# A change to a kernel

A Trainium2 kernel in raw Bass. Each change is traced through the code before it is run; then its result is given, and at the end why.

## The inputs

The reference program's inputs, by name, type and shape:

~~~text
L0_attn_x: float32 [2, 4096, 512]
L0_attn_time_maa_x: float32 [512]
L0_attn_time_maa: float32 [4, 1, 1, 512]
L0_attn_maa_w1: float32 [128, 512]
L0_attn_maa_w2: float32 [4, 32, 512]
L0_attn_decay_w1: float32 [64, 512]
L0_attn_decay_w2: float32 [64, 512]
L0_attn_aaa_w1: float32 [16, 512]
L0_attn_aaa_w2: float32 [16, 512]
L0_attn_kkk_w1: float32 [16, 512]
L0_attn_kkk_w2: float32 [16, 512]
L0_attn_gate_w1: float32 [128, 512]
L0_attn_gate_w2: float32 [128, 512]
L0_attn_ma_w1: float32 [16, 512]
L0_attn_ma_w2: float32 [16, 512]
L0_attn_mk_w1: float32 [16, 512]
L0_attn_mk_w2: float32 [16, 512]
L0_attn_time_decay: float32 [512]
L0_attn_time_faaaa: float32 [512]
L0_attn_time_aaaaa: float32 [512]
L0_attn_time_misc_a: float32 [512]
L0_attn_time_misc_k: float32 [512]
L0_attn_Wr: float32 [512, 512]
L0_attn_Wk: float32 [512, 512]
L0_attn_Wv: float32 [512, 512]
L0_attn_Wo: float32 [512, 512]
L0_attn_ln_w: float32 [512]
L0_attn_ln_b: float32 [512]
L0_ffn_weight_q: int8 [512, 512]
L0_ffn_weight_scale: float32 [512]
L0_ffn_bias: float32 [512]
~~~

## The kernel

This version passes the check below. Parts that the changes do not touch are left out, as marked.

~~~python
from contextlib import ExitStack
import concourse.bass as bass
from concourse import mybir
F32 = mybir.dt.float32
BF16 = mybir.dt.bfloat16
I32 = mybir.dt.int32
ALU = mybir.AluOpType
ACT = mybir.ActivationFunctionType
AX = mybir.AxisListType
P = 128
HS = 32
CHUNK = 32
HALF = CHUNK // 2
TB = 64
# ... lines 15 to 24 left out
def count(i, per_tile, k):
    return i * per_tile + k
def rwkv_ffn_kernel(nc, a, out):
    B, T, C = a["x"].shape
    KB = C // P
    QH = P // HS
# ... lines 31 to 33 left out
    TOK = B * TB
    W = KB * TOK
    NT = T // TB
    assert TOK == P and W == 512 and C % P == 0
    with ExitStack() as ctx:
# ... lines 39 to 46 left out
        w_maa2 = sb("w_maa2", [P, 4, C])
# ... lines 48 to 50 left out
        w2 = sb("w2", [P, 5, C])
        DEC, AAA, MA, KKK, MK = range(5)
        w_gate2 = sb("w_gate2", [P, C])
# ... lines 54 to 58 left out
        ident32 = sb("ident32", [P, HS])
        faaaa_T = sb("faaaa_T", [P, KB, HS])
# ... lines 61 to 75 left out
        mix = sb("mix", [P, KB, B, TB])
        lo = sb("lo", [P, TOK])
        XWA, XK, XV, XRG = range(4)
        xm = [sb(f"xm_{n}", [P, KB, B, TB]) for n in ("wa", "k", "v", "rg")]
        hid = [sb(f"hid_{n}", [P, TOK]) for n in ("wa", "k", "g")]
# ... lines 81 to 90 left out
        r_raw = sb("r_raw", [P, G, CHUNK])
        val = sb("val", [P, W])
        aq = sb("aq", [P, G, 2, CHUNK])
        bt, kt = sb("bt", [P, G, CHUNK]), sb("kt", [P, G, CHUNK])
        spare = w_ffn_int[:].rearrange("p k n two -> p (k n two)").bitcast(F32)
        spare_used = [0]
        def in_spare(groups):
            lo_, hi_ = spare_used[0], spare_used[0] + groups * HS
            assert hi_ <= KB * C * 2
            spare_used[0] = hi_
            return spare[:, lo_:hi_].rearrange("p (g t) -> p g t", t=HS)
        plast = sb("plast", [P, G])
        vT = sb("vT", [P, G, HS])
        bl, kl = in_spare(G), in_spare(G)
        vT_raw = in_spare(G)
        v_sum = sb("v_sum", [P, G])
        qk = in_spare(G)
        qkT = sb("qkT", [P, G, HS])
        rk = sb("rk", [P, G])
        pm = sb("pm", [P, G, 3, CHUNK])
        km = sb("km", [P, G, 3, CHUNK])
        mt = sb("mt", [P, G, CHUNK])
        pt = in_spare(G)
        pw = sb("pw", [P, G, 3, HALF])
        px = pm[:, :, 0, :]
        tx = sb("tx", [P, G, CHUNK])
        te = in_spare(G)
        rhs_sb = sb("rhs_sb", [P, GS, HS])
        u_sb = sb("u_sb", [P, GS, HS])
        state = [sb(f"state{n}", [P, GS, HS]) for n in range(2)]
        s_old = in_spare(GS)
        s_new = in_spare(GS)
        gate = sb("gate", [P, W])
        rkv = sb("rkv", [P, W])
        xres = sb("xres", [P, C])
        y_sb, yc, ysq = sb("y_sb", [P, W]), sb("yc", [P, W]), sb("ysq", [P, W])
        gn_var = sb("gn_var", [P, G])
        gn_rstd = sb("gn_rstd", [P, W])
        bn2, mv2, rs2 = sb("bn2", [P, 6]), sb("mv2", [P, 2]), sb("rs2", [P, 2])
        x2n = sb("x2n", [P, C])
        qs = sb("qs", [P, 3])
        q_bf = sb("q_bf", [P, C], BF16)
        qT = sb("qT", [P, KB, TOK], BF16)
        x2b = sb("x2b", [P, C])
# ... lines 135 to 141 stand in the diff
                             "pool_const", "const_done", "masks_done", "ffn_done"))
        pe_turns = sem("pe_turns")
        (p_xT, p_lo, p_xm, p_hid, p_hg, p_z, p_a, p_ma, p_mk, p_k, p_kkk, p_v, p_r) = (
            sem(f"p_{n}") for n in "xT lo xm hid hg z a ma mk k kkk v r".split())
        (v_st1, v_xn, v_xx, v_mix, v_xm, v_sigc, v_w, v_cum, v_kk, v_sqT, v_kss, v_ss, v_rn, v_kkn, v_a, v_b, v_k1,
         v_wm, v_k, v_q) = (
            sem(f"v_{n}") for n in
            "st1 xn xx mix xm sigc w cum kk sqT kss ss rn kkn a b k1 wm k q".split())
        (a_carry, a_xT, a_lo, a_hid, a_hg, a_z, a_sig, a_a, a_ma, a_mk, a_k, a_sq, a_lnsig, a_p, a_pinv,
         a_lnss, a_rn, a_ew, a_v, a_r) = (
            sem(f"a_{n}") for n in
            "carry xT lo hid hg z sig a ma mk k sq lnsig p pinv lnss rn ew v r".split())
        g_rs1, g_xm, g_k2, g_k3, g_k4, g_b0 = (sem(f"g_{n}") for n in "rs1 xm k2 k3 k4 b0".split())
        (p_sb, p_sk, p_p1, p_p2, p_p3, p_t3, p_t, p_rhs, p_u, p_s, p_g) = (
            sem(f"p_{n}") for n in "sb sk p1 p2 p3 t3 t rhs u s g".split())
        (v_pl, v_vraw, v_vsum, v_vT, v_qkT, v_rk, v_blT, v_klT, v_pm, v_mt, v_km, v_e, v_px, v_p1T, v_te1, v_t1,
         v_p2T, v_t2, v_p3T, v_te, v_t3, v_tx, v_teT, v_t, v_rhs, v_snew, v_state, v_rkv) = (
            sem(f"v_{n}") for n in
            ("pl vraw vsum vT qkT rk blT klT pm mt km e px p1T te1 t1 "
             "p2T t2 p3T te t3 tx teT t rhs snew state rkv").split())
        a_p1, a_p2, a_p3, a_u, a_y, a_g = (sem(f"a_{n}") for n in "p1 p2 p3 u y g".split())
        g_bl, g_kl, g_qk, g_qkf, g_rkv, g_pt, g_ps, g_t0, g_sold = (
            sem(f"g_{n}") for n in "bl kl qk qkf rkv pt ps t0 sold".split())
        p_o, p_qT, p_ffn = (sem(f"p_{n}") for n in "o qT ffn".split())
        (v_ysqT, v_yvar, v_yrs, v_z1, v_z2, v_yg, v_x2, v_st2, v_x2n, v_qs, v_q1, v_q2, v_ffn) = (
            sem(f"v_{n}") for n in "ysqT yvar yrs z1 z2 yg x2 st2 x2n qs q1 q2 ffn".split())
        a_ysq, a_lnv, a_rstd, a_qT = (sem(f"a_{n}") for n in "ysq lnv rstd qT".split())
        g_z3, g_rs2, g_x2b, g_out = (sem(f"g_{n}") for n in "z3 rs2 x2b out".split())
        x_tiles = a["x"].rearrange("b (n t) c -> n b t c", t=TB)
        out_tiles = out.rearrange("b (n t) c -> n b t c", t=TB)
        def rows(name):
            return a[name].rearrange("(k p) n -> p k n", p=P)
        R1 = a["decay_w1"].shape[1]
        R2 = a["aaa_w1"].shape[1]
        RG = a["maa_w2"].shape[1]
        LIN = 64
        assert R1 <= LIN and LIN + 2 * R2 <= ONE_ROW
        mix_loads = [(maa_x[:], a["time_maa_x"]), (maa[:], a["time_maa"]), (w_maa1[:], rows("maa_w1"))]
        mix_padded_loads = [(w_maa2[RG * g:RG * (g + 1), g, :], a["maa_w2"][g]) for g in range(4)] + [
            (w_hwa[:, :, 0:R1], rows("decay_w1")),
            (w_hwa[:, :, LIN:LIN + R2], rows("aaa_w1")),
            (w_hwa[:, :, LIN + R2:LIN + 2 * R2], rows("ma_w1")),
            (w_hk[:, :, 0:R2], rows("kkk_w1")),
            (w_hk[:, :, LIN:LIN + R2], rows("mk_w1")),
        ]
        project_loads = [
            (w_k[:], rows("Wk")),
            (w2[0:R1, DEC, :], a["decay_w2"]),
            (w2[LIN:LIN + R2, AAA, :], a["aaa_w2"]),
            (w2[LIN + R2:LIN + 2 * R2, MA, :], a["ma_w2"]),
            (w2[0:R2, KKK, :], a["kkk_w2"]),
            (w2[LIN:LIN + R2, MK, :], a["mk_w2"]),
            (w2[ONE_ROW:ONE_ROW + 1, DEC, :], a["time_decay"]),
            (w2[ONE_ROW:ONE_ROW + 1, AAA, :], a["time_aaaaa"]),
            (w2[ONE_ROW:ONE_ROW + 1, MA, :], a["time_misc_a"]),
            (w2[ONE_ROW:ONE_ROW + 1, MK, :], a["time_misc_k"]),
            (w_r[:], rows("Wr")), (w_v[:], rows("Wv")), (w_gate1[:], rows("gate_w1")),
        ]
        other_loads = [
            (w_gate2[:], a["gate_w2"]),
# ... lines 202 to 214 left out
        def quad(h):
            return slice(HS * h, HS * h + HS)
        def half(h):
            return slice(GH * h, GH * h + GH)
        def step_half(h):
            return slice(SH * h, SH * h + SH)
# ... lines 221 to 229 left out
        def solutions(bank):
            return bank[:, U_AT:].rearrange("p (g t) -> p g t", t=HS)
# ... lines 232 to 276 left out
        def _(pool):
# ... lines 278 to 285 left out
            def constants():
                pool.memset(w_maa2[:], 0.0).then_inc(zeroed, 1)
                pool.memset(w_hwa[:], 0.0).then_inc(zeroed, 1)
                pool.memset(w_hk[:], 0.0).then_inc(zeroed, 1)
                pool.memset(w2[:], 0.0).then_inc(zeroed, 1)
# ... lines 291 to 329 left out
            def mixed_inputs(i, first, last):
                for n in range(first, last + 1):
                    pool.wait_ge(v_xm, count(i, 4, n + 1))
                    add(xm[n][:], xm[n][:], xT[:, :, :, 1:]).then_inc(g_xm, 1)
            def key_gate(i):
# ... lines 335 to 337 left out
                pool.wait_ge(a_k, count(i, 1, 1))
# ... lines 339 to 363 left out
            def weighted_bonus(m):
                pool.wait_ge(v_qkT, count(m, 1, 1))
                by_block = qkT[:].rearrange("p (k n) t -> p k n t", k=KB)
                mul(by_block, by_block, faaaa_T[:].unsqueeze(2).to_broadcast([P, KB, B * NC, HS])).then_inc(g_qkf, 1)
            def bonus_values(m):
                pool.wait_ge(v_rk, count(m, 1, 1))
                mul(qkT[:], vT_raw, rk[:].unsqueeze(2).to_broadcast([P, G, HS])).then_inc(g_rkv, 1)
            def decayed_state(m, c, h):
                pool.wait_ge(v_state, count(m, STEPS, step(c, h)))
                s = step_half(h)
                pl = plast[:].rearrange("p (g c) -> p g c", c=NC)[:, s, c:c + 1].to_broadcast([P, SH, HS])
# ... lines 375 to 387 left out
            def tile_step(i, mix=True, project=True, solve=True, finish=True):
# ... lines 389 to 408 left out
                if mix:
                    mixed_inputs(j, XWA, XK)
                if finish:
                    norm2_rstd(n)
                if mix:
                    mixed_inputs(j, XV, XV)
# ... lines 415 to 419 left out
                if mix:
                    mixed_inputs(j, XRG, XRG)
# ... lines 422 to 437 left out
        def _(act):
            def run(out_, in_, func, **kw):
                return nc.scalar.activation(out_, in_, func, **kw)
            def front_transposed(i):
                act.wait_ge(g_xm, count(i, 4, 0))
                act.wait_ge(v_mix, count(i, 1, 0))
                run(xT[:, :, :, 0:1], xT[:, :, :, TB:TB + 1], ACT.Copy).then_inc(a_carry, 1)
                act.wait_ge(a_carry, count(i, 1, 1))
                act.wait_ge(p_xT, count(i, 1, 1))
                run(xT[:, :, :, 1:], fb[0][:].rearrange("p (k b t) -> p k b t", k=KB, b=B),
                    ACT.Copy).then_inc(a_xT, 1)
            def low_rank(i):
                act.wait_ge(p_lo, count(i, 1, 1))
                run(lo[:], fb[1][:, 0:TOK], ACT.Tanh).then_inc(a_lo, 1)
            def hidden(i, n):
                act.wait_ge(p_hid, count(i, 2, n + 1))
                bank = fb[n]
                run(hid[n][0:LIN, :], bank[0:LIN, 0:TOK], ACT.Tanh)
                run(hid[n][LIN:, :], bank[LIN:, 0:TOK], ACT.Identity, bias=one_row[LIN:, :]).then_inc(a_hid, 1)
            def gate_hidden(i):
                act.wait_ge(p_hg, count(i, 1, 1))
                run(hid[2][:], fb[1][:, 0:TOK], ACT.Tanh).then_inc(a_hg, 1)
            def keys(i):
                act.wait_ge(p_k, count(i, 1, 1))
                act.wait_ge(g_k4, count(i, 1, 0))
                run(kraw[:], fb[0][:], ACT.Copy).then_inc(a_k, 1)
            def decay_gate(i):
                act.wait_ge(p_z, count(i, 1, 1))
                run(z[:], fb[2][:], ACT.Copy).then_inc(a_z, 1)
                run(sig[:], fb[2][:], ACT.Sigmoid).then_inc(a_sig, 1)
            def squares(i):
                act.wait_ge(v_kk, count(i, 1, 1))
                act.wait_ge(v_sqT, count(i, 1, 0))
                run(sq[:], kk[:], ACT.Square).then_inc(a_sq, 1)
            def a_gate(i):
                act.wait_ge(p_a, count(i, 1, 1))
                act.wait_ge(v_b, count(i, 1, 0))
                run(ga[:], fb[0][:], ACT.Sigmoid).then_inc(a_a, 1)
            def ma_gate(i):
                act.wait_ge(p_ma, count(i, 1, 1))
                run(gma[:], fb[1][:], ACT.Sigmoid).then_inc(a_ma, 1)
            def mk_gate(i):
                act.wait_ge(p_mk, count(i, 1, 1))
                run(gmk[:], fb[0][:], ACT.Sigmoid).then_inc(a_mk, 1)
            def log_sigmoid(i):
                act.wait_ge(v_sigc, count(i, 1, 1))
                run(lnsig[:], lnsig[:], ACT.Ln).then_inc(a_lnsig, 1)
            def log_squares(i):
                act.wait_ge(v_ss, count(i, 1, 1))
                run(kss[:], kss[:], ACT.Ln, scale=SS_SCALE).then_inc(a_lnss, 1)
            def exponentials(i):
                act.wait_ge(a_lnss, count(i, 1, 1))
                run(kss[:], kss[:], ACT.Exp, scale=-0.5, bias=ss_shift[:]).then_inc(a_rn, 1)
                act.wait_ge(v_cum, count(i, 1, 1))
                run(pinv[:], cum[:], ACT.Exp, scale=-DECAY_SCALE).then_inc(a_pinv, 1)
                cum_c = cum[:].rearrange("p (g t) -> p g t", t=CHUNK)
                act.wait_ge(v_pl, count(i, 1, 0))
                run(pdec[:, :, 1:], cum_c, ACT.Exp, scale=DECAY_SCALE).then_inc(a_p, 1)
            def key_decay(i):
                act.wait_ge(v_wm, count(i, 1, 1))
                run(z[:], z[:], ACT.Exp).then_inc(a_ew, 1)
            def queries(i):
                act.wait_ge(p_r, count(i, 1, 1))
                act.wait_ge(v_q, count(i, 1, 0))
                run(r_raw[:], fb[1][:].rearrange("p (g t) -> p g t", t=CHUNK), ACT.Copy).then_inc(a_r, 1)
            def values(i):
                act.wait_ge(p_v, count(i, 1, 1))
                act.wait_ge(v_vraw, count(i, 1, 0))
                run(val[:], fb[2][:], ACT.Copy).then_inc(a_v, 1)
            def power(m, h, ready, done):
                act.wait_ge(ready, count(m, 2, h + 1))
                run(pw[:, half(h), 0, :], stacked(rb[h], 3)[:, :, 0, :], ACT.Copy).then_inc(done, 1)
            def power1(m, h):
                act.wait_ge(p_p1, count(m, 2, h + 1))
                act.wait_ge(g_t0, count(m, 2, h + 1))
                run(pw[:, half(h), 0, :], stacked(rb[h], 2)[:, :, 0, :], ACT.Copy).then_inc(a_p1, 1)
            def solution(m, c, h):
                act.wait_ge(p_u, count(m, STEPS, step(c, h)))
                run(u_sb[:, step_half(h)], solutions(step_bank(c, h)), ACT.Copy).then_inc(a_u, 1)
            def outputs(m, c, h):
                act.wait_ge(v_snew, count(m, STEPS, step(c, h)))
                act.wait_ge(v_z1, count(m, 1, 0))
                run(y_sb[:].rearrange("p (g c t) -> p g c t", c=NC, t=CHUNK)[:, step_half(h), c, :],
                    step_part(step_bank(c, h), OUT), ACT.Copy).then_inc(a_y, 1)
# ... lines 522 to 528 stand in the diff
                run(ysq[:], y_sb[:], ACT.Square).then_inc(a_ysq, 1)
            def log_variance(n):
                act.wait_ge(v_yvar, count(n, 1, 1))
                run(gn_var[:], gn_var[:], ACT.Ln, scale=1.0 / HS, bias=gn_eps[:]).then_inc(a_lnv, 1)
            def inverse_deviation(n):
                act.wait_ge(a_lnv, count(n, 1, 1))
                run(gn_var[:], gn_var[:], ACT.Exp, scale=-0.5).then_inc(a_rstd, 1)
            def quantised(n):
                act.wait_ge(p_qT, count(n, 1, 1))
                run(qT[:], ob[:].bitcast(BF16)[:, 0:W].rearrange("p (k t) -> p k t", k=KB),
                    ACT.Copy).then_inc(a_qT, 1)
            def tile_step(i, mix=True, project=True, solve=True, finish=True):
                j, m, n = i + 1, i - 1, i - 2
                if finish:
                    squared_heads(n)
                if project:
                    keys(i)
                    squares(i)
                    decay_gate(i)
                    a_gate(i)
                if project:
                    ma_gate(i)
                    mk_gate(i)
                if solve:
                    power1(m, 0)
                    power1(m, 1)
                if finish:
                    log_variance(n)
                if project:
                    log_sigmoid(i)
                if mix:
                    front_transposed(j)
                if solve:
                    power(m, 0, p_p2, a_p2)
                if project:
                    log_squares(i)
                if solve:
                    power(m, 1, p_p2, a_p2)
                if finish:
                    inverse_deviation(n)
                if solve:
                    power(m, 0, p_p3, a_p3)
                if project:
                    exponentials(i)
                if solve:
# ... lines 574 to 594 left out
                if finish:
                    quantised(n)
                if mix:
                    hidden(j, 1)
                if solve:
                    for h in range(2):
                        outputs(m, 1, h)
            act.wait_ge(const_done, 1)
            tile_step(-1, project=False, solve=False, finish=False)
            tile_step(0, solve=False, finish=False)
            act.wait_ge(ffn_done, 1)
            tile_step(1, finish=False)
            with act.Fori(2, NT - 1) as i:
                tile_step(i)
            tile_step(NT - 1, mix=False)
            tile_step(NT, mix=False, project=False)
            tile_step(NT + 1, mix=False, project=False, solve=False)
        @block.vector
        def _(dve):
            V = nc.vector
            def tt(out_, in0, in1, op):
                return V.tensor_tensor(out_, in0, in1, op)
            def by_chunk(t):
                return t[:].rearrange("p (g t) -> p g t", t=CHUNK)
            def norm_input(i):
                dve.wait_ge(x_loaded, count(i, 32, 32))
                V.bn_stats(bn1[:], xin[:]).then_inc(v_st1, 1)
                dve.wait_ge(v_st1, count(i, 3, 1))
                V.memset(rs1[:], 0.0)
                V.bn_aggr(mv1[:], bn1[:]).then_inc(v_st1, 1)
                dve.wait_ge(v_st1, count(i, 3, 2))
                V.tensor_scalar(rs1[:, 0:1], mv1[:, 1:2], LN_EPS, None, ALU.add).then_inc(v_st1, 1)
            def normalised(i):
                dve.wait_ge(g_rs1, count(i, 1, 1))
                dve.wait_ge(p_xT, count(i, 1, 0))
                V.tensor_scalar(xn[:], xin[:], mv1[:, 0:1], rs1[:, 1:2], ALU.subtract,
                                ALU.mult).then_inc(v_xn, 1)
            def shift_mix(i):
                dve.wait_ge(a_xT, count(i, 1, 1))
                tt(xx[:], xT[:, :, :, 0:TB], xT[:, :, :, 1:], ALU.subtract).then_inc(v_xx, 1)
                dve.wait_ge(v_xx, count(i, 1, 1))
                for k in range(KB):
                    ins = V.scalar_tensor_tensor(mix[:, k], xx[:, k], maa_x[:, k:k + 1], xT[:, k, :, 1:],
                                                 ALU.mult, ALU.add)
                ins.then_inc(v_mix, 1)
# ... lines 640 to 645 stand in the diff
                        ins = V.scalar_tensor_tensor(
                            xm[n][:, k], bank[:, k * TOK:(k + 1) * TOK].rearrange("p (b t) -> p b t", b=B),
                            maa[:, g, k:k + 1], xx[:, k], ALU.add, ALU.mult)
                    ins.then_inc(v_xm, 1)
            def removal_keys(i):
                dve.wait_ge(p_kkk, count(i, 1, 1))
                dve.wait_ge(a_k, count(i, 1, 1))
                tt(kk[:], fb[1][:], kraw[:], ALU.add).then_inc(v_kk, 1)
            def decay_sums(i):
                dve.wait_ge(a_sig, count(i, 1, 1))
                V.tensor_scalar(lnsig[:], sig[:], SIG_FLOOR, None, ALU.max).then_inc(v_sigc, 1)
                V.tensor_tensor_scan(cum[:], chunk_reset[:], sig[:], 0.0, ALU.mult, ALU.add).then_inc(v_cum, 1)
            def key_norm(i):
                dve.wait_ge(a_sq, count(i, 1, 1))
                V.transpose(by_chunk(rn), by_chunk(sq)).then_inc(v_sqT, 1)
                dve.wait_ge(v_sqT, count(i, 1, 1))
                V.tensor_reduce(kss[:], by_chunk(rn), AX.X, ALU.add).then_inc(v_kss, 1)
                dve.wait_ge(v_kss, count(i, 1, 1))
                V.tensor_scalar(kss[:], kss[:], KK_FLOOR, None, ALU.max).then_inc(v_ss, 1)
            def key_gate(i):
                dve.wait_ge(a_ma, count(i, 1, 1))
                dve.wait_ge(g_k4, count(i, 1, 0))
                V.scalar_tensor_tensor(kmod[:], gma[:], -1.0, ga[:], ALU.add, ALU.mult).then_inc(v_k1, 1)
            def key_decay(i):
                dve.wait_ge(a_lnsig, count(i, 1, 1))
                tt(z[:], z[:], lnsig[:], ALU.min).then_inc(v_w, 1)
                dve.wait_ge(v_w, count(i, 1, 1))
                dve.wait_ge(a_mk, count(i, 1, 1))
                V.scalar_tensor_tensor(z[:], z[:], -0.5, gmk[:], ALU.add, ALU.mult).then_inc(v_wm, 1)
            def removal_directions(i):
                dve.wait_ge(a_rn, count(i, 1, 1))
                V.transpose(by_chunk(rn), kss[:].unsqueeze(2).to_broadcast([P, G, CHUNK])).then_inc(v_rn, 1)
                dve.wait_ge(v_rn, count(i, 1, 1))
                tt(kk[:], kk[:], rn[:], ALU.mult).then_inc(v_kkn, 1)
            def undecayed(i):
                dve.wait_ge(g_b0, count(i, 1, 1))
                dve.wait_ge(a_pinv, count(i, 1, 1))
                V.scalar_tensor_tensor(bt[:], by_chunk(ga), -1.0, by_chunk(pinv), ALU.mult,
                                       ALU.mult).then_inc(v_b, 1)
                dve.wait_ge(g_k4, count(i, 1, 1))
                tt(kt[:], by_chunk(kmod), by_chunk(pinv), ALU.mult).then_inc(v_k, 1)
            def decayed(i):
                dve.wait_ge(v_kkn, count(i, 1, 1))
                dve.wait_ge(a_p, count(i, 1, 1))
                dve.wait_ge(p_rhs, count(i, STEPS, 0))
                tt(aq[:, :, 0, :], by_chunk(kk), pdec[:, :, 0:CHUNK], ALU.mult).then_inc(v_a, 1)
                dve.wait_ge(a_r, count(i, 1, 1))
# ... lines 693 to 696 left out
            def token_major_values(m):
# ... lines 698 to 702 left out
                V.scalar_tensor_tensor(vT[:], v_sum[:].unsqueeze(2).to_broadcast([P, G, HS]), -1.0 / HS, vT_raw,
# ... lines 704 to 782 left out
            def head_norm(n):
# ... lines 784 to 788 left out
                for k in range(KB):
                    c = slice(k * TOK, (k + 1) * TOK)
# ... lines 791 to 793 left out
            def gate_heads(n):
                dve.wait_ge(g_z3, count(n, 1, 1))
                dve.wait_ge(a_g, count(n, 1, 1))
                tt(yc[:], yc[:], gate[:], ALU.mult).then_inc(v_yg, 1)
# ... lines 798 to 826 left out
            def tile_step(i, mix=True, project=True, solve=True, finish=True):
# ... lines 828 to 837 left out
                if project:
                    removal_keys(i)
# ... lines 840 to 880 left out
                if mix:
                    mixed_inputs(j, XWA, XWA)
# ... lines 883 to 888 left out
                if mix:
                    mixed_inputs(j, XK, XK)
# ... lines 891 to 894 left out
                if mix:
                    mixed_inputs(j, XV, XV)
# ... lines 897 to 906 left out
                if mix:
                    mixed_inputs(j, XRG, XRG)
# ... lines 909 to 919 left out
            dve.wait_ge(loaded, LOADED)
            V.tensor_copy(w_ffn[:], w_ffn_int[:, :, :, 0]).then_inc(ffn_done, 1)
            dve.wait_ge(ffn_done, 1)
            V.memset(te, 0.0)
            V.transpose(faaaa_T[:], faaaa[:].unsqueeze(2).to_broadcast([P, KB, HS])).then_inc(ffn_done, 1)
            dve.wait_ge(masks_done, 1)
            tile_step(1, finish=False)
            with dve.Fori(2, NT - 1) as i:
                tile_step(i)
            tile_step(NT - 1, mix=False)
            tile_step(NT, mix=False, project=False)
            tile_step(NT + 1, mix=False, project=False, solve=False)
        @block.tensor
        def _(pe):
            mm = nc.tensor.matmul
            def full(bank, weights, x, blocks, n=TOK):
                for o in blocks:
                    for k in range(KB):
                        ins = mm(bank[:, o * n:(o + 1) * n], weights[:, k, o * P:(o + 1) * P],
                                 x[:, k].rearrange("p b t -> p (b t)"), start=(k == 0), stop=(k == KB - 1))
                return ins
            def second(bank, weights, hidden, blocks):
                for o in blocks:
                    ins = mm(bank[:, o * TOK:(o + 1) * TOK], weights[:, o * P:(o + 1) * P], hidden[:],
                             start=True, stop=True)
                return ins
            def systems(groups):
                return [(n, g, quad(h)) for n, g in groups for h in range(QH)]
            def half_systems(h):
                return systems([(n, GH * h + n) for n in range(GH)])
            def part_of(all_systems, part):
                size = len(all_systems) // 2
                return all_systems[part * size:(part + 1) * size]
            def step_systems(c, h):
                return systems([(j, (SH * h + j) * NC + c) for j in range(SH)])
            def hold():
                pe.sem_inc(pe_turns, 1)
            def transposed_input(i):
                pe.wait_ge(v_xn, count(i, 1, 1))
                pe.wait_ge(a_mk, count(i, 1, 0))
                for k in range(KB):
                    ins = nc.tensor.transpose(fb[0][:, k * TOK:(k + 1) * TOK], xn[:, k * P:(k + 1) * P], ident[:])
                ins.then_inc(p_xT, 1)
            def low_rank(i):
# ... lines 964 to 984 stand in the diff
            def keys(i, blocks):
                if blocks[0] == 0:
                    pe.wait_ge(a_hid, count(i, 2, 1))
                    pe.wait_ge(g_xm, count(i, 4, XK + 1))
# ... lines 989 to 1012 stand in the diff
                ins = second(fb[1], w2[:, MA, :], hid[0], blocks)
                if blocks[-1] == KB - 1:
                    ins.then_inc(p_ma, 1)
            def mk_gate(i, blocks):
                if blocks[0] == 0:
                    pe.wait_ge(a_a, count(i, 1, 1))
                ins = second(fb[0], w2[:, MK, :], hid[1], blocks)
                if blocks[-1] == KB - 1:
                    ins.then_inc(p_mk, 1)
            def queries(i, blocks):
                if blocks[0] == 0:
                    pe.wait_ge(g_xm, count(i, 4, XRG + 1))
                    pe.wait_ge(a_ma, count(i, 1, 1))
                ins = full(fb[1], w_r, xm[XRG], blocks)
                if blocks[-1] == KB - 1:
# ... lines 1028 to 1033 stand in the diff
                    pe.wait_ge(g_xm, count(i, 4, XV + 1))
                    pe.wait_ge(a_sig, count(i, 1, 1))
                ins = full(fb[2], w_v, xm[XV], blocks)
                if blocks[-1] == KB - 1:
                    ins.then_inc(p_v, 1)
# ... lines 1039 to 1045 stand in the diff
                for n, g, q in part_of(half_systems(h), part):
                    ins = mm(bank[q, 64 * n:64 * n + 64], keys_[q, g, :],
                             aq[q, g].rearrange("p j t -> p (j t)"), start=True, stop=True)
                return ins
            def scores_b(m, h, part):
                if h == 0 and part == 0:
                    pe.wait_ge(v_q, count(m, 1, 1))
                    pe.wait_ge(a_y, count(m, STEPS, 0))
                    hold()
                ins = scores(rb[h], h, part, bt)
                if part == 1:
                    ins.then_inc(p_sb, 1)
            def scores_k(m, h, part):
                if h == 0 and part == 0:
                    pe.wait_ge(v_k, count(m, 1, 1))
                    hold()
                ins = scores(rb[2 + h], h, part, kt)
                if part == 1:
                    ins.then_inc(p_sk, 1)
            def power1(m, h, part):
                if part == 0:
                    pe.wait_ge(g_pt, count(m, 2, h + 1))
                    pe.wait_ge(g_ps, count(m, 2, h + 1))
                    hold()
                for n, g, q in part_of(half_systems(h), part):
                    ins = mm(rb[h][q, CHUNK * n:CHUNK * (n + 1)], pt[q, g, :],
                             pw[q, g, 0:2].rearrange("p j t -> p (j t)"), start=True, stop=True)
                if part == 1:
                    ins.then_inc(p_p1, 1)
            def square_and_apply(m, h, part, transposed, sums, done):
                if part == 0:
                    pe.wait_ge(transposed, count(m, 2, h + 1))
                    pe.wait_ge(sums, count(m, 2, h + 1))
                    hold()
                for n, g, q in part_of(half_systems(h), part):
                    ins = mm(rb[h][q, 3 * HALF * n:3 * HALF * (n + 1)], pt[q, g, :],
                             pw[q, g].rearrange("p j t -> p (j t)"), start=True, stop=True)
                if part == 1:
                    ins.then_inc(done, 1)
            def power2(m, h, part):
                if part == 0:
                    pe.wait_ge(g_t0, count(m, 2, h + 1))
                square_and_apply(m, h, part, v_p1T, v_te1, p_p2)
            def power3(m, h, part):
                square_and_apply(m, h, part, v_p2T, v_t1, p_p3)
            def half_inverse(m, h, part):
# ... lines 1092 to 1095 left out
                for n, g, q in part_of(half_systems(h), part):
                    ins = mm(rb[h][q, CHUNK * n:CHUNK * (n + 1)], pt[q, g, :],
# ... lines 1098 to 1100 left out
            def inverse(m, h, part):
# ... lines 1102 to 1105 left out
                for n, g, q in part_of(half_systems(h), part):
                    ins = mm(rb[h][q, HALF * n:HALF * (n + 1)], pt[q, g, :], pw[q, g, 2, :], start=True, stop=True)
                if part == 1:
                    ins.then_inc(p_t, 1)
            def from_values(m, c, h, part):
# ... lines 1111 to 1118 left out
                for j, g, q in part_of(step_systems(c, h), part):
                    mm(bank[q, 3 * CHUNK * j:3 * CHUNK * (j + 1)], vT[q, g, :], km[q, g].rearrange("p j t -> p (j t)"),
                       start=(j == 0), stop=False, skip_group_check=True)
            def from_state(m, c, h):
# ... lines 1123 to 1125 left out
                for j, g, q in step_systems(c, h):
                    ins = mm(bank[q, 3 * CHUNK * j:3 * CHUNK * j + 2 * CHUNK], old[q, SH * h + j, :],
                             aq[q, g].rearrange("p j t -> p (j t)"), start=False, stop=False, skip_group_check=True)
                ins.then_inc(p_rhs, 1)
            def solve_step(m, c, h):
                bank = step_bank(c, h)
                pe.wait_ge(v_t, count(m, 2, h + 1))
                pe.wait_ge(v_rhs, count(m, STEPS, step(c, h)))
                hold()
                for j, g, q in step_systems(c, h):
                    ins = mm(bank[q, U_AT + HS * j:U_AT + HS * (j + 1)], tx[q, g, :], rhs_sb[q, SH * h + j, :],
                             start=False, stop=True, skip_group_check=True)
                ins.then_inc(p_u, 1)
            def from_solutions(m, c, h):
                bank = step_bank(c, h)
                if c == 0 and h == 0:
                    pe.wait_ge(v_blT, count(m, 1, 1))
                pe.wait_ge(a_u, count(m, STEPS, step(c, h)))
                hold()
                for j, g, q in step_systems(c, h):
                    ins = mm(bank[q, 3 * CHUNK * j + CHUNK:3 * CHUNK * (j + 1)], u_sb[q, SH * h + j, :],
                             pm[q, g, 1:3].rearrange("p j t -> p (j t)"), start=False, stop=True,
                             skip_group_check=True)
                ins.then_inc(p_s, 1)
            def project_out(n, blocks):
                if blocks[0] == 0:
                    pe.wait_ge(v_yg, count(n, 1, 1))
                    pe.wait_ge(v_ffn, count(n, 1, 0))
                for k in blocks:
                    ins = mm(ob[:], yc[:, k * TOK:(k + 1) * TOK], w_o[:, k, :], start=(k == 0), stop=(k == KB - 1))
                if blocks[-1] == KB - 1:
                    ins.then_inc(p_o, 1)
            def quantised(n):
                pe.wait_ge(v_q2, count(n, 1, 1))
                for k in range(KB):
                    ins = nc.tensor.transpose(ob[:].bitcast(BF16)[:, k * TOK:(k + 1) * TOK],
                                              q_bf[:, k * P:(k + 1) * P], ident_bf[:])
                ins.then_inc(p_qT, 1)
            def feed_forward(n):
                pe.wait_ge(a_qT, count(n, 1, 1))
                for k in range(KB):
                    ins = mm(ob[:], qT[:, k, :], w_ffn[:, k, :], start=(k == 0), stop=(k == KB - 1))
                ins.then_inc(p_ffn, 1)
            def tile_step(i, mix=True, project=True, solve=True, finish=True):
                j, m, n = i + 1, i - 1, i - 2
                if project:
                    keys(i, [0])
                    keys(i, [1])
                    keys(i, [2])
                    keys(i, [3])
                if solve:
# ... lines 1177 to 1192 stand in the diff
                if project:
                    ma_gate(i, [0, 1])
                    ma_gate(i, [2, 3])
                    mk_gate(i, [0, 1])
                if solve:
                    scores_k(m, 1, 0)
                    scores_k(m, 1, 1)
                    power1(m, 0, 0)
                if project:
                    mk_gate(i, [2, 3])
                    queries(i, [0])
                if solve:
                    power1(m, 0, 1)
                    power1(m, 1, 0)
                    power1(m, 1, 1)
                if mix:
                    transposed_input(j)
                if project:
                    queries(i, [1])
                    queries(i, [2])
                if solve:
                    power2(m, 0, 0)
                    power2(m, 0, 1)
                    power2(m, 1, 0)
                if project:
                    queries(i, [3])
                    values(i, [0])
                if solve:
                    power2(m, 1, 1)
                    power3(m, 0, 0)
                    power3(m, 0, 1)
                if project:
                    values(i, [1])
                    values(i, [2])
                if solve:
                    power3(m, 1, 0)
                    power3(m, 1, 1)
                    half_inverse(m, 0, 0)
                if project:
                    values(i, [3])
                if mix:
                    low_rank(j)
                if solve:
                    half_inverse(m, 0, 1)
                    half_inverse(m, 1, 0)
# ... lines 1238 to 1253 stand in the diff
                    inverse(m, 0, 1)
                    inverse(m, 1, 0)
                    inverse(m, 1, 1)
                if finish:
                    project_out(n, [1])
                    project_out(n, [2])
                if solve:
                    from_state(m, 0, 0)
                    from_state(m, 0, 1)
                    from_values(m, 1, 0, 0)
# ... lines 1264 to 1278 stand in the diff
                    from_values(m, 1, 1, 1)
                    from_solutions(m, 0, 0)
# ... lines 1281 to 1296 stand in the diff
                    solve_step(m, 1, 1)
                    from_solutions(m, 1, 0)
                    from_solutions(m, 1, 1)
                if finish:
                    quantised(n)
                if mix:
                    hidden(j, 1)
                if finish:
                    feed_forward(n)
            pe.wait_ge(const_done, 1)
            pe.wait_ge(mix_loaded, MIX_LOADED)
            tile_step(-1, project=False, solve=False, finish=False)
            pe.wait_ge(project_loaded, PROJECT_LOADED)
            tile_step(0, solve=False, finish=False)
            pe.wait_ge(loaded, LOADED)
            pe.wait_ge(ffn_done, 1)
            tile_step(1, finish=False)
            with pe.Fori(2, NT - 1) as i:
                tile_step(i)
            tile_step(NT - 1, mix=False)
            tile_step(NT, mix=False, project=False)
            tile_step(NT + 1, mix=False, project=False, solve=False)
def kernel(**inputs):
    import numpy as np
    import concourse.bacc as bacc
    from concourse.bass_utils import run_bass_kernel_spmd
    def turned(v):
        return np.ascontiguousarray(np.asarray(v).T)
    def by_channel(v):
        v = np.asarray(v)
        v = v.reshape(*v.shape[:-1], v.shape[-1] // P, P)
        return np.ascontiguousarray(np.moveaxis(v, -1, 0))
    given = {n.removeprefix("L0_attn_").removeprefix("L0_ffn_"): np.asarray(v) for n, v in inputs.items()}
    laid = {}
    for n, v in given.items():
        if n in ("maa_w1", "decay_w1", "aaa_w1", "kkk_w1", "gate_w1", "ma_w1", "mk_w1", "Wr", "Wk", "Wv", "Wo",
                 "weight_q"):
            v = turned(v)
        elif n == "time_maa":
            v = by_channel(v.reshape(4, -1))
        elif n in ("time_maa_x", "time_faaaa", "ln_w", "ln_b"):
            v = by_channel(v)
        elif n in ("time_decay", "time_aaaaa", "time_misc_a", "time_misc_k"):
            v = v.reshape(1, -1)
# ... lines 1341 to 1350 left out
~~~

## The check

Each version is built for the chip and then run in the instruction-level simulator with its race detector on. The run must end, and the outputs must be finite and agree with the reference within bounds. A version can fail by a data race, a semaphore race, a deadlock, NaN or inf, wrong values, a read of memory that it has not written, or a refusal by the build. The simulator fills memory that was never written with NaN and refuses most reads of bytes that still belong to an earlier tile.

## Change 1, to the kernel above

~~~diff
--- before.py
+++ after.py
@@ -135,7 +135,7 @@
         o_sb = sb("o_sb", [P, C])
         banks = [ctx.enter_context(nc.psum_tensor(f"bank{n}", [P, 512], F32)) for n in range(8)]
         fb, ob, rb = banks[:3], banks[3], banks[4:]
-        MIX_BANK = (2, 0, 2, 2)
+        MIX_BANK = (2, 0, 2, 0)
         (x_loaded, res_loaded, stored, mix_loaded, project_loaded, loaded, zeroed, pool_const, const_done, masks_done,
          ffn_done) = (
             sem(n) for n in ("x_loaded", "res_loaded", "stored", "mix_loaded", "project_loaded", "loaded", "zeroed",
@@ -522,7 +522,7 @@
             def output_gate(m):
                 act.wait_ge(p_g, count(m, 1, 1))
                 act.wait_ge(v_yg, count(m, 1, 0))
-                run(gate[:], fb[0][:], ACT.Copy).then_inc(a_g, 1)
+                run(gate[:], fb[1][:], ACT.Copy).then_inc(a_g, 1)
             def squared_heads(n):
                 act.wait_ge(a_y, count(n, STEPS, STEPS))
                 act.wait_ge(v_ysqT, count(n, 1, 0))
@@ -640,6 +640,8 @@
             def mixed_inputs(i, first, last):
                 for n in range(first, last + 1):
                     dve.wait_ge(p_xm, count(i, 4, n + 1))
+                    if n == XRG:
+                        dve.wait_ge(p_hg, count(i, 1, 0))
                     g = (1, 2, 3, 0)[n]
                     bank = fb[MIX_BANK[n]]
                     for k in range(KB):
@@ -964,21 +966,26 @@
                 pe.wait_ge(v_mix, count(i, 1, 1))
                 pe.wait_ge(a_r, count(i, 1, 0))
                 full(fb[1], w_maa1, mix, [0]).then_inc(p_lo, 1)
-            def mixed_input(i, n, blocks):
+            def mixed_pair(i, first, blocks):
                 if blocks[0] == 0:
-                    if n == XWA:
+                    if first == XWA:
                         pe.wait_ge(a_lo, count(i, 1, 1))
                         pe.wait_ge(a_v, count(i, 1, 0))
-                    if n == XV:
-                        pe.wait_ge(v_xm, count(i, 4, XWA + 1))
-                    if n == XRG:
-                        pe.wait_ge(v_xm, count(i, 4, XV + 1))
-                ins = second(fb[MIX_BANK[n]], w_maa2[:, (1, 2, 3, 0)[n], :], lo, blocks)
-                if blocks[-1] == KB - 1:
-                    ins.then_inc(p_xm, 1)
+                    if first == XV:
+                        pe.wait_ge(v_xm, count(i, 4, XK + 1))
+                for o in blocks:
+                    for n in (first, first + 1):
+                        g = (1, 2, 3, 0)[n]
+                        rows_ = slice(RG * g, RG * (g + 1))
+                        ins = mm(fb[MIX_BANK[n]][:, o * TOK:(o + 1) * TOK], w_maa2[rows_, g, o * P:(o + 1) * P],
+                                 lo[rows_, :], start=True, stop=True)
+                        if o == KB - 1:
+                            ins.then_inc(p_xm, 1)
             def hidden(i, n):
                 x, w = ((xm[XWA], w_hwa), (xm[XK], w_hk))[n]
                 pe.wait_ge(g_xm, count(i, 4, n + 1))
+                if n == 0:
+                    pe.wait_ge(v_xm, count(i, 4, XRG + 1))
                 if n == 1:
                     pe.wait_ge(a_hg, count(i, 1, 0))
                 full(fb[n], w, x, [0]).then_inc(p_hid, 1)
@@ -989,24 +996,24 @@
                 ins = full(fb[0], w_k, xm[XK], blocks)
                 if blocks[-1] == KB - 1:
                     ins.then_inc(p_k, 1)
-            def removal_keys(i, blocks):
+            def removal_keys_and_a_gate(i, blocks):
                 if blocks[0] == 0:
                     pe.wait_ge(a_hid, count(i, 2, 2))
-                ins = second(fb[1], w2[:, KKK, :], hid[1], blocks)
-                if blocks[-1] == KB - 1:
-                    ins.then_inc(p_kkk, 1)
+                    pe.wait_ge(a_k, count(i, 1, 1))
+                for o in blocks:
+                    at, col = slice(o * TOK, (o + 1) * TOK), slice(o * P, (o + 1) * P)
+                    ins = mm(fb[1][:, at], w2[0:HS, KKK, col], hid[1][0:HS, :], start=True, stop=True)
+                    if o == KB - 1:
+                        ins.then_inc(p_kkk, 1)
+                    ins = mm(fb[0][:, at], w2[LIN:, AAA, col], hid[0][LIN:, :], start=True, stop=True)
+                    if o == KB - 1:
+                        ins.then_inc(p_a, 1)
             def decay_gate(i, blocks):
                 if blocks[0] == 0:
                     pe.wait_ge(v_xm, count(i, 4, XRG + 1))
                 ins = second(fb[2], w2[:, DEC, :], hid[0], blocks)
                 if blocks[-1] == KB - 1:
                     ins.then_inc(p_z, 1)
-            def a_gate(i, blocks):
-                if blocks[0] == 0:
-                    pe.wait_ge(a_k, count(i, 1, 1))
-                ins = second(fb[0], w2[:, AAA, :], hid[0], blocks)
-                if blocks[-1] == KB - 1:
-                    ins.then_inc(p_a, 1)
             def ma_gate(i, blocks):
                 if blocks[0] == 0:
                     pe.wait_ge(v_kk, count(i, 1, 1))
@@ -1028,6 +1035,7 @@
                     ins.then_inc(p_r, 1)
             def gate_hidden(i):
                 pe.wait_ge(a_r, count(i, 1, 1))
+                pe.wait_ge(a_g, count(i, 1, 0))
                 full(fb[1], w_gate1, xm[XRG], [0]).then_inc(p_hg, 1)
             def values(i, blocks):
                 if blocks[0] == 0:
@@ -1039,7 +1047,7 @@
             def output_gate(m, blocks):
                 if blocks[0] == 0:
                     pe.wait_ge(a_hg, count(m, 1, 1))
-                ins = second(fb[0], w_gate2, hid[2], blocks)
+                ins = second(fb[1], w_gate2, hid[2], blocks)
                 if blocks[-1] == KB - 1:
                     ins.then_inc(p_g, 1)
             def scores(bank, h, part, keys_):
@@ -1177,16 +1185,14 @@
                     scores_b(m, 0, 0)
                     scores_b(m, 0, 1)
                 if project:
-                    removal_keys(i, [0, 1])
-                    removal_keys(i, [2, 3])
+                    removal_keys_and_a_gate(i, [0, 1])
+                    removal_keys_and_a_gate(i, [2, 3])
                     decay_gate(i, [0, 1])
                 if solve:
                     scores_b(m, 1, 0)
                     scores_b(m, 1, 1)
                 if project:
                     decay_gate(i, [2, 3])
-                    a_gate(i, [0, 1])
-                    a_gate(i, [2, 3])
                 if solve:
                     scores_k(m, 0, 0)
                     scores_k(m, 0, 1)
@@ -1238,16 +1244,14 @@
                     half_inverse(m, 1, 1)
                     from_values(m, 0, 0, 0)
                 if mix:
-                    mixed_input(j, XWA, [0, 1])
-                    mixed_input(j, XWA, [2, 3])
-                    mixed_input(j, XK, [0, 1])
+                    mixed_pair(j, XWA, [0, 1])
                 if solve:
                     from_values(m, 0, 0, 1)
                     from_values(m, 0, 1, 0)
                     from_values(m, 0, 1, 1)
                     inverse(m, 0, 0)
                 if mix:
-                    mixed_input(j, XK, [2, 3])
+                    mixed_pair(j, XWA, [2, 3])
                 if finish:
                     project_out(n, [0])
                 if solve:
@@ -1264,15 +1268,14 @@
                 if finish:
                     project_out(n, [3])
                 if mix:
-                    mixed_input(j, XV, [0, 1])
+                    mixed_pair(j, XV, [0, 1])
                 if solve:
                     from_values(m, 1, 0, 1)
                     solve_step(m, 0, 0)
                     solve_step(m, 0, 1)
                     from_values(m, 1, 1, 0)
                 if mix:
-                    mixed_input(j, XV, [2, 3])
-                    pe.wait_ge(v_xm, count(j, 4, XK + 1))
+                    mixed_pair(j, XV, [2, 3])
                 if solve:
                     output_gate(m, [0, 1])
                     output_gate(m, [2, 3])
@@ -1281,16 +1284,10 @@
                     from_solutions(m, 0, 1)
                 if project:
                     gate_hidden(i)
-                if mix:
-                    mixed_input(j, XRG, [0, 1])
                 if solve:
                     from_state(m, 1, 0)
                     from_state(m, 1, 1)
                     solve_step(m, 1, 0)
-                if mix:
-                    mixed_input(j, XRG, [2, 3])
-                if solve:
-                    pe.wait_ge(a_g, count(m, 1, 1))
                 if mix:
                     hidden(j, 0)
                 if solve:
~~~

### Trace

1. Hunks in order.
   - `MIX_BANK` moves XRG from bank fb[2] to fb[0].
   - ACT `output_gate` reads fb[1] instead of fb[0].
   - DVE `mixed_inputs` gains a wait on p_hg for XRG.
   - `mixed_input` becomes `mixed_pair`: K=32 row slices of `w_maa2` and `lo`, banks 2 and 0 interleaved, semaphore p_xm.
   - `hidden(·,0)` gains a v_xm wait.
   - `removal_keys` and `a_gate` merge, with row slices 0:32 and 64:128, banks fb[1] and fb[0].
   - `gate_hidden` gains an a_g wait.
   - PE `output_gate` writes fb[1].
   - The PE schedule is regrouped; two inline waits go (v_xm for XK, and a_g before `hidden(j, 0)`).

2. Are the row slices legal and equal in value? `w_maa2[RG * g:RG * (g + 1), g, :]` is the only nonzero block of slot g, so the slice keeps every nonzero term. The four loads stack RG rows each; RG=32 gives starts 32, 64, 96 and 0, each a row-tile start. For KKK, the load is `w2[0:R2, KKK, :]`. `LIN + 2 * R2 <= ONE_ROW` with ONE_ROW at most 127 gives R2 ≤ 31, so 0:32 covers it. AAA has rows LIN..LIN+R2 and ONE_ROW, all inside `LIN:`. Rows between are zeroed by `pool.memset(w2[:], 0.0)`. Values agree.

3. Do two row tiles meet in one bank? The Trainium skill's PSUM page says different row tiles may not write one bank at once. In `mixed_pair(XWA)` rows 32:64 go to fb[2] and rows 64:96 to fb[0]; in the XV pair rows 96:128 go to fb[2] and 0:32 to fb[0]. Within a pair the banks differ, and between pairs stands `pe.wait_ge(v_xm, count(i, 4, XK + 1))`, by which time DVE has read both. KKK goes to fb[1], AAA to fb[0]. Next on fb[1] is `ma_gate`, behind v_kk; next on fb[0] is `mk_gate`, behind a_a. No meeting. Each group is one start/stop matmul, so cleared written bits lose nothing.

4. p_xm counts: in the pair, at o=3, n=first increments and then n=first+1, so for tile j the values are 4j+1..4j+4 in the order DVE expects. First trip j=0: 1, 2, then 3, 4. Consistent.

5. Does the first pair overwrite unread fb[0] or fb[2]? `a_v` count(j,1,0)=i+1 covers values(i) in fb[2]. fb[0] last held the transposed input; ACT `a_xT` precedes v_mix and hence low_rank and `a_lo`, which is waited on. Closed.

6. xm[XRG] is now rewritten by DVE possibly before `gate_hidden(i)` has read it. The added `dve.wait_ge(p_hg, count(i, 1, 0))` needs p_hg ≥ j=i+1, exactly gate_hidden(i). For j=0 it needs 0, and for j=1 it needs 1, supplied in step 0. Closed.

7. `hidden(j, 0)` overwrites fb[0], last holding XRG; `pe.wait_ge(v_xm, count(i, 4, XRG + 1))` covers it. `decay_gate` on fb[2] also follows all four DVE reads. `keys` waits for a_hid. The dropped a_g wait before `hidden(j, 0)` is no longer about fb[0].

8. Could the new waits form a cycle? PE `gate_hidden(i)` waits a_g ≥ i, from ACT output_gate(i-1), whose p_g PE issues earlier. This hangs if ACT puts gate_hidden(i) or solution(m,1,·) before output_gate(m); that ACT order (lines 574 to 594) is left out. Likewise DVE lines 897 to 906 before XRG are left out; the rhs of step (1,·) there would be served, since from_state(m,1,·) precedes hidden(j,0). The earlier XK wait lies after from_state(m,0,·), and p_u is consumed by ACT, so the printed lines show no cycle.

9. The merged block waits `a_k`; PE has issued keys(i) before it, and ACT keys precedes squares. p_kkk and then p_a both precede p_z on PE, while ACT takes z then a. No cycle.

10. fb[1] now has a new writer, `output_gate(m)`. What read of fb[1] must finish first? In a middle step, i=2: queries(2) writes fb[1], ACT copies it (a_r=3), low_rank(3) waits `a_r, count(i, 1, 0)`=3, ACT Tanh gives a_lo, and mixed_pair waits a_lo. So output_gate(1) is ordered. After it, gate_hidden(2) waits a_g ≥ 2, and hidden(3,1) waits a_hg ≥ 3. Closed for steps with mix.

11. Step NT-1 is `tile_step(NT - 1, mix=False)` with project and solve on. PE still runs `queries(NT-1)` into fb[1]; low_rank and mixed_pair are absent, and with them the waits on a_r and a_lo. Then output_gate(NT-2) runs with only `pe.wait_ge(a_hg, count(m, 1, 1))`, that is a_hg ≥ NT-1, met in step NT-2. The explicit `pe.wait_ge(a_r, count(i, 1, 1))` sits in gate_hidden, after output_gate. So no direct wait separates ACT's `run(r_raw[:], fb[1]...)` from PE's new write.

12. Does some other chain order it? Earlier PE waits in that step include v_t and v_rhs from `solve_step(m, 0, ·)`. They reach ACT through power(m,·,p_p3). ACT prints power(m,0,p_p3) and exponentials(i) before the left-out lines, with queries(i) inside those. a_u is waited only in from_solutions, after output_gate. DVE takes a_r in `decayed(i)`, behind `p_rhs, count(i, STEPS, 0)`, which needs from_state(m,1,·), also after output_gate. A chain through ACT key_decay, Pool and DVE undecayed is conceivable, but its order lies in left-out lines. No printed line closes it.

13. Did the old version share this? Old output_gate wrote fb[0], last used in that step by mk_gate(NT-1). ACT does mk_gate before power1, and power2 on PE depends on those later results, so it was ordered. The exposure is new with fb[1].

14. Step NT: project is off; fb[1] last held gate_hidden(NT-1), and output_gate(NT-1) waits a_hg ≥ NT. Fine.

15. Weighing: values, row tiles and the loop's middle steps hold. The ACT order in step 8 is a possible hang, but nothing printed supports it. The strongest fault is step NT-1, where PE's write of fb[1] is unordered against ACT's read of the queries, a bank conflict in kind. A left-out chain could still close it, so the forecast is a data race with moderate confidence.

Verdict before the run: it fails with a data race (chance of passing: 42 in 100).

### Result

The version failed with a data race.

~~~text
PsumBankConflict: PSUM bank conflict (core 0): PE WRITE(bank1) and the earlier Activation READ(bank1) both use PSUM bank 1, partitions 0-31, and nothing orders them: the earlier instruction is Activation instruction #2652 and engine PE is only synchronized with Activation instructions through #2651.
Prior Instruction I-938 : ACT Activation wait:S[v_q]>=63 out=[dt.float32@r_raw_set:[[512, 128], [1, 512]]] in=[dt.float32@bank1_set:[[512, 128], [1, 512]], 0, 1, 0] func=ActivationFunctionType.Copy  update:S[a_r]++1
Current Instruction I-4793 :  PE Matmult wait:S[a_hg]>=63 out=[dt.float32@bank1_set:[[512, 128], [1, 128]]] in=[dt.float32@hid_g_set:[[128, 128], [1, 128]], dt.float32@w_gate2_set:[[512, 128], [1, 128]]] start_tensor_calc=True stop_tensor_calc=True tile_size=(128, 128) tile_position=(0, 0) 
~~~

## Trying a fix

Step 11 found this fault. With `v_q` and `a_hg` at 63, ACT I-938 is queries(63), and PE I-4793 is output_gate(62), in the step without mix. The repair must supply `a_r` at 64 before that write, only where project holds; step NT never reaches 65.

~~~diff
--- before.py
+++ after.py
@@ -1278,4 +1278,6 @@
                     mixed_pair(j, XV, [2, 3])
                 if solve:
+                    if project:
+                        pe.wait_ge(a_r, count(i, 1, 1))
                     output_gate(m, [0, 1])
                     output_gate(m, [2, 3])
~~~

The wait puts ACT's copy of the queries before every later PE write to fb[1]. The count is reachable: steps with mix already wait for the same value earlier, in `low_rank(j)`, so the ACT order likely serves it without mix too. The next `a_r` increment needs a later `p_r`, so the wait itself brings no semaphore race. What remains is a second fault hidden behind the first, which looks unlikely from the printed bank uses. Chance of passing: 88 in 100.

The patched version passed the check.

The run confirms that the wait orders the queries copy before the gate's write to bank 1; the patched version was not run on a chip. It cures the fault and keeps the new banks. With mix on, the wait repeats the one in `low_rank(j)`, and the later `a_r` wait in `gate_hidden(i)` is now redundant. Only in the step without mix does the wait add an order that was missing. That ACT serves the count there was inferred partly from left-out lines; the run bears it out.

## Why change 1 failed

The rule that decides it, from the message and the PSUM page of the Trainium skill, is that two engines on one bank and quadrant must be ordered. That page says hardware does not arbitrate: if timing lets the two meet, a run on the chip can end with an error and wrong data. Before change 1 the gate wrote `fb[0]`, away from the bank of the queries.

The trace in hindsight. The forecast was right. Step 11 decided it, and the message's two waits of 63 confirm its step. Step 12 left open a chain through left-out lines; the message closes it, since PE was not synchronized with ACT as far as the copy.

Step 8's possible hang also rested on left-out ACT and DVE lines. The patched version keeps those waits, adds one more, and ends, so it does not hang in the simulator.

To carry over. When a PSUM write moves to another bank, find the wait or chain of waits that orders it after the other engines' earlier accesses to that bank, and repeat this for each peeled step whose flags drop a block holding one of those waits.
